# Schedule assertions for the early node blocks, and the tensor engine's wait on the vector engine's output adds in the last steps of the fast path

A Trainium2 kernel in raw Bass, reviewed for correctness before it was run.

## The reference

~~~python
import numpy as np
import jax
import jax.numpy as jnp
def _softmax(x, axis=-1):
    return jax.nn.softmax(x, axis=axis)
def _gelu(x):
    return jax.nn.gelu(x, approximate=True)
def _silu(x):
    return jax.nn.silu(x)
def _sigmoid(x):
    return jax.nn.sigmoid(x)
def _layernorm(x, axis=-1, eps=1e-05):
    m = jnp.mean(x, axis=axis, keepdims=True)
    v = jnp.var(x, axis=axis, keepdims=True)
    return (x - m) / jnp.sqrt(v + eps)
def _scatter_add(tgt, idx, src, axis=0):
    return tgt.at[idx].add(src)
def _segment_sum(src, seg, n):
    return jax.ops.segment_sum(src, seg, n)
kernel_name = 'mk_gnn_preln_d1_gnn_r8_6d69e6'
def setup_inputs(seed: int=0):
    np.random.seed(seed)
    _w = jnp.asarray
    def _rec_inputs():
        import jax
        import jax.numpy as jnp
        _gk = jax.random.key(seed)
        x = -0.0005121 + 1.001 * jax.random.normal(jax.random.fold_in(_gk, 1), (6250, 64), jnp.float32)
        src = jax.random.randint(jax.random.fold_in(_gk, 2), (200000,), 0, 6250, jnp.int32)
        dst = jnp.minimum((6250 * jax.random.uniform(jax.random.fold_in(_gk, 3), (200000,)) ** 2.0).astype(jnp.int32), 49999)
        _o = jnp.argsort(dst, stable=True)
        src = src[_o]
        dst = dst[_o]
        edge_attr_8 = -4.12889e-05 + 1 * jax.random.normal(jax.random.fold_in(_gk, 12), (200000, 8), jnp.float32)
        return (x, src, dst, edge_attr_8)
    x, src, dst, edge_attr_8 = _rec_inputs()
    def _L0_gnn_setup():
        import jax, jax.numpy as jnp
        import numpy as np
        N_NODES = 6250
        N_EDGES = 100000
        D = 64
        N_BASIS = 8
        key = jax.random.key(seed)
        ks = jax.random.split(key, 16)
        inp = {'p': jax.random.normal(ks[0], (N_NODES, D), dtype=jnp.float32), 'idx_i': jax.random.randint(ks[1], (N_EDGES,), 0, N_NODES), 'idx_j': jax.random.randint(ks[2], (N_EDGES,), 0, N_NODES), 'basis': jax.random.normal(ks[3], (N_EDGES, N_BASIS), dtype=jnp.float32), 'pp_W1': jax.random.normal(ks[4], (D, D), dtype=jnp.float32) / np.sqrt(D), 'pp_b1': jnp.zeros((D,), dtype=jnp.float32), 'pp_W2': jax.random.normal(ks[5], (D, D), dtype=jnp.float32) / np.sqrt(D), 'pp_b2': jnp.zeros((D,), dtype=jnp.float32), 'pi_W1': jax.random.normal(ks[6], (2 * D, D), dtype=jnp.float32) / np.sqrt(2 * D), 'pi_b1': jnp.zeros((D,), dtype=jnp.float32), 'pi_W2': jax.random.normal(ks[7], (D, D), dtype=jnp.float32) / np.sqrt(D), 'pi_b2': jnp.zeros((D,), dtype=jnp.float32), 'pi_W3': jax.random.normal(ks[8], (D, D * N_BASIS), dtype=jnp.float32) / np.sqrt(D), 'ii_W1': jax.random.normal(ks[9], (D, D), dtype=jnp.float32) / np.sqrt(D), 'ii_b1': jnp.zeros((D,), dtype=jnp.float32), 'ii_W2': jax.random.normal(ks[10], (D, D), dtype=jnp.float32) / np.sqrt(D), 'ii_b2': jnp.zeros((D,), dtype=jnp.float32)}
        return inp
    _L0_gnn_all = _L0_gnn_setup()
    _L0_gnn_in = {k: v for k, v in _L0_gnn_all.items() if k in ('pp_W1', 'pp_b1', 'pp_W2', 'pp_b2', 'pi_W1', 'pi_b1', 'pi_W2', 'pi_b2', 'pi_W3', 'ii_W1', 'ii_b1', 'ii_W2', 'ii_b2')}
    del _L0_gnn_all
    return {'x': x, 'src': src, 'dst': dst, 'edge_attr_8': edge_attr_8, 'L0_gnn_pp_W1': _L0_gnn_in['pp_W1'], 'L0_gnn_pp_b1': _L0_gnn_in['pp_b1'], 'L0_gnn_pp_W2': _L0_gnn_in['pp_W2'], 'L0_gnn_pp_b2': _L0_gnn_in['pp_b2'], 'L0_gnn_pi_W1': _L0_gnn_in['pi_W1'], 'L0_gnn_pi_b1': _L0_gnn_in['pi_b1'], 'L0_gnn_pi_W2': _L0_gnn_in['pi_W2'], 'L0_gnn_pi_b2': _L0_gnn_in['pi_b2'], 'L0_gnn_pi_W3': _L0_gnn_in['pi_W3'], 'L0_gnn_ii_W1': _L0_gnn_in['ii_W1'], 'L0_gnn_ii_b1': _L0_gnn_in['ii_b1'], 'L0_gnn_ii_W2': _L0_gnn_in['ii_W2'], 'L0_gnn_ii_b2': _L0_gnn_in['ii_b2']}
def reference(x, src, dst, edge_attr_8, L0_gnn_pp_W1, L0_gnn_pp_b1, L0_gnn_pp_W2, L0_gnn_pp_b2, L0_gnn_pi_W1, L0_gnn_pi_b1, L0_gnn_pi_W2, L0_gnn_pi_b2, L0_gnn_pi_W3, L0_gnn_ii_W1, L0_gnn_ii_b1, L0_gnn_ii_W2, L0_gnn_ii_b2):
    import jax
    import jax.numpy as jnp
    def _L0_gnn_ref(p, idx_i, idx_j, basis, pp_W1, pp_b1, pp_W2, pp_b2, pi_W1, pi_b1, pi_W2, pi_b2, pi_W3, ii_W1, ii_b1, ii_W2, ii_b2):
        import jax, jax.numpy as jnp
        import numpy as np
        N_NODES = 6250
        N_EDGES = 100000
        D = 64
        N_BASIS = 8
        p1 = jnp.tanh(p @ pp_W1 + pp_b1) @ pp_W2 + pp_b2
        inter = jnp.concatenate([p1[idx_i], p1[idx_j]], axis=-1)
        inter = inter @ pi_W1 + pi_b1
        inter = inter @ pi_W2 + pi_b2
        inter = inter @ pi_W3
        inter = inter.reshape(inter.shape[0], D, N_BASIS)
        i1 = jnp.einsum('ecb,eb->ec', inter, basis)
        i1 = jnp.tanh(i1 @ ii_W1 + ii_b1) @ ii_W2 + ii_b2
        out = jax.ops.segment_sum(i1, idx_j, num_segments=p1.shape[0])
        return out
    h = jnp.maximum(_layernorm(x, axis=-1), 0.0)
    x = x + _L0_gnn_ref(h, src, dst, edge_attr_8, L0_gnn_pp_W1, L0_gnn_pp_b1, L0_gnn_pp_W2, L0_gnn_pp_b2, L0_gnn_pi_W1, L0_gnn_pi_b1, L0_gnn_pi_W2, L0_gnn_pi_b2, L0_gnn_pi_W3, L0_gnn_ii_W1, L0_gnn_ii_b1, L0_gnn_ii_W2, L0_gnn_ii_b2)
    return x
_drawn_inputs = setup_inputs
def setup_inputs(seed=0):
    import zlib
    import numpy as np
    out = dict(_drawn_inputs(seed))
    spreads = {'L0_gnn_pp_b1': (0.0, 0.1),
     'L0_gnn_pp_b2': (0.0, 0.1),
     'L0_gnn_pi_b1': (0.0, 0.1),
     'L0_gnn_pi_b2': (0.0, 0.1),
     'L0_gnn_ii_b1': (0.0, 0.1),
     'L0_gnn_ii_b2': (0.0, 0.1)}
    factors = {}
    for name, (base, spread) in spreads.items():
        noise = np.random.default_rng([zlib.crc32(name.encode()), seed]).standard_normal(out[name].shape)
        drawn = base * np.exp(spread * noise) if base else spread * noise
        out[name] = jnp.asarray(drawn.astype(out[name].dtype))
    for name, factor in factors.items():
        out[name] = (out[name] * factor).astype(out[name].dtype)
    return out
~~~

## The kernel before

This version passed the check below.

Parts that the change does not touch are left out, as marked.

~~~python
from contextlib import ExitStack
import numpy as np
import concourse.bass as bass
from concourse import mybir
def program(nc, x, src, dst, edge_attr, pp_W1, pp_b1, pp_W2, pp_b2, pi_W1, pi_b1, pi_W2, pi_b2, pi_W3,
            ii_W1, ii_b1, ii_W2, ii_b2, out, u_tab, v_tab, loc_tab):
    f32, i32, u32, bf16 = mybir.dt.float32, mybir.dt.int32, mybir.dt.uint32, mybir.dt.bfloat16
    ALU, ACT, AX = mybir.AluOpType, mybir.ActivationFunctionType, mybir.AxisListType
    N, D = x.shape
    E, NB = edge_attr.shape
    P = 128
    EPS = 1e-5
    NPP = 50
    NP = N // NPP
    PAIRS = NPP // 2
    CHUNKS = [(q, min(4, PAIRS - q)) for q in range(0, PAIRS, 4)]
    NC = len(CHUNKS)
    HALF = 24
    X_CUTS = [0, 8, 24, 50]
    ON_ACT = (5, 6)
    SHARES = (slice(0, 112), slice(112, NP))
    TILES = 4
    GE = P * TILES
    FULL = E // GE
    PART = (E - FULL * GE) // TILES
    NG = FULL + 1
    RB = 4
    RQ = -(-NG // RB)
    W = P // 3
    BW = 512
    NBLK = -(-N // BW)
    F = NB * D
    FC = F // P
    NBT = TILES * NB
    QT = P // TILES
    UR = 8
    VR = 4
    HR = 4
    BR = 8
    BT = 4
    PIECE = 16
    PIECES = -(-FULL // PIECE)
    LD = 8
    UN = UR
    EARLY = N // 5 * 4
    EPP, LPP = EARLY // NP, (N - EARLY) // NP
    SLICE = 6
    Y_PER = 3
    BLOCKS = EPP + LPP - 2
    BATCHES = BLOCKS // SLICE
    LATE_G = NG - 33
    Y_STEP = LATE_G + 9
    LAST_G = NG - 7
    LAST_FROM = EARLY + (BLOCKS - EPP) * NP
    IN_LOOP = (NG - 1 - Y_STEP - 8) // Y_PER
    LOOP_END = Y_STEP // UN * UN
    TURN = NG - 4
    assert EPP * NP == EARLY and LPP * NP == N - EARLY and LPP == 10 and BLOCKS == BATCHES * SLICE
    assert Y_STEP + Y_PER * BATCHES == NG and EPP // SLICE * Y_PER + Y_STEP - 3 >= LAST_G - Y_PER and SLICE == 2 * Y_PER
    assert NP * NPP == N and PART * TILES + FULL * GE == E and F == FC * P and NG <= PIECE * PIECES
    assert 3 * NB <= QT == 32 and UN % BR == 0 and 2 * D == P and RQ <= P
    ctx = ExitStack()
    with ctx:
        def sb(name, shape, dt=f32):
            return ctx.enter_context(nc.sbuf_tensor(name, shape, dt))
        def sem(name):
            return ctx.enter_context(nc.semaphore(name))
        def sems(name, n):
            return [sem(f"{name}{i}") for i in range(n)]
        x_sb = sb("x_sb", [NP, NPP * D])
        basis = sb("basis", [P, NG * NBT])
        src_e = sb("src_e", [P, NG * TILES], i32)
        loc_e = sb("loc_e", [P, NG * TILES])
        dst_e = loc_e[:, :].bitcast(i32)
        base_row = sb("base_row", [1, NG], i32)
        acc_all = sb("acc_all", [P, NBLK * BW])
        acc = acc_all[0:D + 1, :]
        ident = sb("ident", [P, P])
        ident_b = sb("ident_b", [P, P], bf16)
        iota_f = sb("iota_f", [P, BW])
        iota_i = sb("iota_i", [P, 2], i32)
        iota_p = sb("iota_p", [P, 3])
        iota_8 = sb("iota_8", [P, 1])
        spread = sb("spread", [P, NB, D], bf16)
        g_sb = sb("g_sb", [P, FC, D])
        w_out = sb("w_out", [D + 1, D])
        z_bias = sb("z_bias", [P, 1])
        s_bias = sb("s_bias", [P, 1])
        fast = sb("fast", [1, 1], i32)
        u_rows = sb("u_rows", [P, UR, TILES, D])
        v_win = sb("v_win", [3 * W, VR, D], bf16)
        loc_bc = sb("loc_bc", [P, VR, GE], bf16)
        hot_t = sb("hot_t", [3 * W, 2, GE], bf16)
        hot = sb("hot", [P, HR, TILES, W])
        st_sb = sb("st_sb", [P, 2, GE])
        b_parts = sb("b_parts", [P, 2 * PIECE, TILES, QT], bf16)
        b_rest = sb("b_rest", [P, PIECE, TILES, NB])
        bt_sb = sb("bt_sb", [P, BR, P], bf16)
        o_sb = sb("o_sb", [P, 2, FC, GE])
        tt_sb = sb("tt_sb", [P, 2, 2 * P])
        t_sb = sb("t_sb", [P, 2, TILES, D + 1])
        idx_u = sb("idx_u", [P, TILES], i32)
        idx_v = sb("idx_v", [P, TILES], i32)
        v_rows = sb("v_rows", [P, TILES, 3, D], bf16)
        s_sb = sb("s_sb", [P, TILES, D])
        dcur = sb("dcur", [P, TILES])
        dhot = sb("dhot", [P, TILES])
        hot_blk = o_sb[:, 1, :, :]
        w1 = sb("w1", [P, P])
        b1col = sb("b1col", [P, 1])
        p2 = sb("p2", [D, D])
        iw1 = sb("iw1", [D, D])
        wraw = sb("wraw", [D, 3, D])
        w3 = sb("w3", [D, D * NB])
        wt = sb("wt", [D, 3, D])
        a12 = sb("a12", [D, 2, D])
        w3t = sb("w3t", [D, F])
        b2col = sb("b2col", [D, 1])
        pb1col = sb("pb1col", [D, 1])
        b2row = sb("b2row", [1, D])
        uvw = sb("uvw", [P, 2, P])
        stats = sb("stats", [NP, 7, NPP])
        rowst = sb("rowst", [RQ, 5, RB])
        span1 = sb("span1", [1, 4])
        ones1 = sb("ones1", [1, P])
        zero1 = sb("zero1", [P, 1])
        dst_raw = sb("dst_raw", [RQ, RB, GE], i32)
        loc_rows = sb("loc_rows", [RQ, RB, TILES, P], bf16)
        a_t = acc_all[:, 0:PAIRS * NP]
        def v_part(c):
            start = PAIRS * NP + 12 * D * c if c < 4 else 12 * D * (c - 4)
            return acc_all[0:NP, start:start + 3 * D * CHUNKS[c][1]].bitcast(bf16).rearrange(
                "p (i w d) -> p i w d", w=3, d=D)
        h_t = st_sb[:, :, 0:4 * NP]
        u_out = basis[0:NP, 8 * PIECE * NBT:8 * PIECE * NBT + NPP * D].rearrange("p (i d) -> p i d", d=D)
        v_rest = loc_bc[0:NP].rearrange("p r e -> p (r e)").bitcast(f32).rearrange("p (r i d) -> p r i d", r=2, d=D)
        node_area = o_sb[0:NP, :, :, :].rearrange("p a c e -> p (a c e)")
        xn = node_area[:, 0:NPP * D].rearrange("p (i d) -> p i d", d=D)
        bn = node_area[:, NPP * D:NPP * (D + 6)].rearrange("p (i s) -> p i s", s=6)
        spread_ps = ctx.enter_context(nc.psum_tensor("spread_ps", [P, TILES, FC * P], f32))
        bank = [spread_ps[:, i, :] for i in range(TILES)] + [
            ctx.enter_context(nc.psum_tensor(f"bank{i}", [P, 512], f32))[:, :] for i in range(TILES, 8)]
        s_ps = [bank[4][:, 0:2 * P], bank[5][:, 0:2 * P]]
        z_ps, t_ps = bank[6][:, 0:2 * P], bank[6][:, 2 * P:2 * P + TILES * D]
        seg_ps = bank[7][0:D + 1, 0:W]
        y_area = bank[7][0:NP, 2 * D:2 * D + SLICE * D]
        iota_ps = bank[7][:, D:D + W]
        pick_ps = bank[7][0:3 * W, D + W:D + W + 1]
        blk_ps = bank[7][0:D + 1, :]
        x_in = sems("x_in", len(X_CUTS) - 1)
        w1_in = sem("w1_in")
        w2_in = sem("w2_in")
        weights_in = sem("weights_in")
        padded = sem("padded")
        consts = sem("consts")
        rows_in = sem("rows_in")
        first = sem("first")
        var_made = sem("var_made")
        sq_done = sem("sq_done")
        scales = sem("scales")
        normed_v = sem("normed_v")
        normed_a = sem("normed_a")
        wprep_pe = sem("wprep_pe")
        wprep_act = sem("wprep_act")
        made = sem("made")
        ht_ps_ready = sem("ht_ps_ready")
        ht_ready = sem("ht_ready")
        a_ps_ready = sem("a_ps_ready")
        a_ready = sem("a_ready")
        u_ps_ready = sem("u_ps_ready")
        u_ready = sem("u_ready")
        u_stored = sem("u_stored")
        v_ps_ready = sem("v_ps_ready")
        v_first = sem("v_first")
        v_rested = sem("v_rested")
        v_second = sem("v_second")
        v_ready = sem("v_ready")
        v_stored = sem("v_stored")
        rows_done = sem("rows_done")
        loc_made = sem("loc_made")
        loc_stored = sem("loc_stored")
        starts_ps = sem("starts_ps")
        flag_ready = sem("flag_ready")
        base_read = sem("base_read")
        loc_ps = sem("loc_ps")
        acc_zero = sem("acc_zero")
        held = sem("held")
        ld = sems("ld", LD)
        last_in = sem("last_in")
        cols_in = sem("cols_in")
        u_in = sems("u_in", UR)
        v_in = sems("v_in", VR)
        loc_in = sems("loc_in", VR)
        part1 = sem("part1_")
        part1r = sem("part1r")
        part2 = sem("part2_")
        part3 = sem("part3_")
        loc_ready = sem("loc_ready")
        iota_ready = sem("iota_ready")
        hot_t_ready = sem("hot_t_ready")
        hot_ready = sem("hot_ready")
        s_ready = sem("s_ready")
        st_ready = sem("st_ready")
        turned = sem("turned")
        spread_ready = sem("spread_ready")
        o_ready = sem("o_ready")
        z_ready = sem("z_ready")
        tt_ready = sem("tt_ready")
        t_ps_ready = sem("t_ps_ready")
        t_ready = sem("t_ready")
        seg_ready = sem("seg_ready")
        acc_done = sem("acc_done")
        last_st = sem("last_st")
        last_o = sem("last_o")
        g_idx = sem("g_idx")
        g_rows = sem("g_rows")
        g_s = sem("g_s")
        g_ps = sem("g_ps")
        g_turned = sem("g_turned")
        g_st = sem("g_st")
        g_spread = sem("g_spread")
        g_o = sem("g_o")
        g_z = sem("g_z")
        g_tt = sem("g_tt")
        g_tps = sem("g_tps")
        g_t = sem("g_t")
        g_hot = sem("g_hot")
        g_seg = sem("g_seg")
        acc_ready = sem("acc_ready")
        y_ps = sem("y_ps")
        y_ready = sem("y_ready")
        x_again = sem("x_again")
        stored = sem("stored")
        block = ctx.enter_context(nc.Block())
        def nodes_of(c):
            q0, n = CHUNKS[c]
            return slice(2 * q0, 2 * (q0 + n)), 2 * n
        def ld_count(k):
            return 32 * (k // LD + 1)
        HALVES = (slice(0, TILES // 2), slice(TILES // 2, TILES))
        N_WEIGHTS = 8
        STEPS = range(NG + 5)
        def slices_of(b):
            return range(SLICE * b, SLICE * b + SLICE)
        def has(g):
            return 0 <= g < NG
        late_cols = slice(BLOCKS * D, NPP * D)
        def store_blocks(eng, lo, hi, some):
            blocks = out[EARLY:N, :].rearrange("(i p) d -> p i d", p=NP)
            eng.dma_start(blocks[some, lo - EPP:hi - EPP, :], x_sb[some, lo * D:hi * D].rearrange(
                "p (i d) -> p i d", d=D)).then_inc(stored, 16)
        @block.sync
        def _(sp):
            xv = x.rearrange("(p i) d -> p (i d)", i=NPP)
            for k, (lo, hi) in enumerate(zip(X_CUTS, X_CUTS[1:])):
                for some in SHARES:
                    sp.dma_start(x_sb[some, lo * D:hi * D], xv[some, lo * D:hi * D]).then_inc(x_in[k], 16)
            edges = edge_attr[0:FULL * GE, :].rearrange("(g p j) b -> p g (j b)", p=P, j=TILES)
            bv = basis[:, :].rearrange("p (g f) -> p g f", f=NBT)
# ... lines 260 to 317 left out
            def load_x():
                for some in SHARES:
                    sp.dma_start(x_sb[some, 0:EPP * D], x[0:EARLY, :].rearrange("(p i) d -> p (i d)", i=EPP)[some, :]
                                 ).then_inc(x_again, 16)
                    sp.dma_start(x_sb[some, EPP * D:].rearrange("p (i d) -> p i d", d=D),
                                 x[EARLY:N, :].rearrange("(i p) d -> p i d", p=NP)[some]).then_inc(x_again, 16)
            oe = out[0:EARLY, :].rearrange("(p i) d -> p (i d)", i=EPP)
            def store_batch(b):
                lo, hi = slices_of(b).start, slices_of(b).stop
                sp.wait_ge(y_ready, b + 1)
                for some in SHARES:
                    if lo < EPP:
                        cols = slice(lo * D, min(hi, EPP) * D)
                        sp.dma_start(oe[some, cols], x_sb[some, cols]).then_inc(stored, 16)
                    if hi > EPP:
                        store_blocks(sp, max(lo, EPP), hi, some)
            def store_rest(first):
                for b in range(first, BATCHES):
                    store_batch(b)
                sp.wait_ge(y_ready, BATCHES + 1)
                store_blocks(sp, BLOCKS, NPP, SHARES[0])
                sp.wait_ge(stored, 32 * (BATCHES + 1 + (EPP % SLICE > 0)))
            with sp.If(is_fast):
                store_v()
                for n in range(NG):
                    if has(n):
                        g = n
                        k = g // PIECE + 2
                        if g % PIECE == 0 and k < PIECES:
                            if k >= LD:
                                sp.wait_ge(part1, k - LD + 1)
# ... lines 349 to 352 left out
                        if g == PIECE // 2:
                            load_x()
                        b, r = divmod(g - Y_STEP - 8, Y_PER)
                        if r == 0 and 0 <= b < IN_LOOP:
                            store_batch(b)
                        start = sp.value_load(base_row[0:1, g:g + 1], min_val=0, max_val=N - W)
# ... lines 359 to 437 left out
        def _(act):
# ... lines 439 to 561 left out
            def store_rest():
                act.wait_ge(y_ready, BATCHES + 1)
                store_blocks(act, BLOCKS, NPP, SHARES[1])
            with act.If(is_fast):
                for n in STEPS:
                    if has(n) and n < TURN:
                        make_s(n)
                    if has(n - 2):
                        make_t(n - 2)
                    if has(n) and n >= TURN:
                        make_s(n)
                store_rest()
# ... lines 574 to 584 left out
        def _(dve):
# ... lines 586 to 677 left out
            nc.vector.tensor_reduce(out=span1[:, 0:1], in_=bank[3][0:1, 0:NG], axis=AX.X, op=ALU.max)
            nc.vector.tensor_reduce(out=span1[:, 1:2], in_=bank[2][0:1, LATE_G:NG], axis=AX.X, op=ALU.min)
            nc.vector.tensor_reduce(out=span1[:, 2:3], in_=bank[2][0:1, LAST_G:NG], axis=AX.X, op=ALU.min)
            dve.drain()
            nc.vector.tensor_scalar(span1[:, 1:2], span1[:, 1:2], float(EARLY), float(W), ALU.is_lt, ALU.mult)
# ... lines 683 to 771 left out
            def add_late():
                dve.wait_ge(y_ps, BATCHES + 1)
                nc.vector.tensor_tensor(x_sb[:, late_cols], x_sb[:, late_cols],
                                        bank[0][0:NP, 0:(NPP - BLOCKS) * D], ALU.add).then_inc(y_ready, 1)
            with dve.If(is_fast):
# ... lines 777 to 785 left out
                for n in STEPS:
                    if n == 4:
                        dve.wait_ge(acc_zero, 1)
                    if has(n - 4):
                        g = n - 4
                        start = dve.value_load(base_row[0:1, g:g + 1], min_val=LAST_FROM if g >= LAST_G else EARLY if g >= LATE_G else 0,
                                               max_val=N - W)
                        window = acc_all[0:D + 1, bass.ds(start, W)]
# ... lines 794 to 807 left out
                    if has(n - 4):
                        nc.vector.tensor_tensor(window, window, seg_ps, ALU.add).then_inc(acc_done, 1)
                    b, r = divmod(n - Y_STEP - Y_PER, Y_PER)
                    if r == 0 and 0 <= b < BATCHES:
                        dve.wait_ge(x_again, 64)
                        add_early(b)
                    k = n // PIECE + 1
                    if k < PIECES:
# ... lines 816 to 821 left out
                        if n % PIECE == 12:
                            split_third(k)
                    if n % BT == 2 and has(n + 2):
                        turn((n + 2) // BT)
                    if has(n - 1):
# ... lines 827 to 838 left out
            with dve.Else():
# ... lines 840 to 888 left out
                dve.wait_ge(x_again, 64)
                for b in range(BATCHES):
                    add_early(b)
                add_late()
        @block.tensor
        def _(pe):
            TWICE = (slice(0, D), slice(D, P))
# ... lines 896 to 916 left out
                                 stop=True).then_inc(a_ps_ready, 1)
            def layer2(c, side, to):
                q0, n = CHUNKS[c]
                for q in range(n):
                    last = nc.tensor.matmul(
                        to[0:NP, q * 2 * D:(q + 1) * 2 * D].rearrange("p (i d) -> p i d", d=D),
                        a_t[:, (q0 + q) * NP:(q0 + q + 1) * NP], uvw[:, :, side * D:(side + 1) * D],
                        start=True, stop=True)
                return last
            def u_rows_of(c):
                pe.wait_ge(a_ready, c + 1)
                if c == 0:
                    pe.wait_ge(wprep_act, 3)
                if c >= 2:
                    pe.wait_ge(u_ready, c - 1)
                layer2(c, 0, bank[4 + c % 2]).then_inc(u_ps_ready, 1)
            def v_rows_of(c):
                if c >= 4:
                    pe.wait_ge(v_rested, c - 3)
                layer2(c, 1, bank[c % 4]).then_inc(v_ps_ready, 1)
            def warm(n):
                for _ in range(n):
                    nc.tensor.matmul(bank[7][:, 0:P], ident[:], ident[:], start=True, stop=True)
            pe.wait_ge(consts, 1)
            warm(10)
            pe.wait_ge(w2_in, 48)
            for k in range(3):
                last = nc.tensor.transpose(bank[6][0:D, k * D:(k + 1) * D], wraw[:, k, :], ident[0:D, 0:D])
            last.then_inc(wprep_pe, 1)
            pe.wait_ge(wprep_act, 1)
            for k in range(2):
                last = nc.tensor.matmul(bank[6][0:D, k * D:(k + 1) * D], wt[:, 1 + k, :], p2[:], start=True,
                                        stop=True)
            last.then_inc(wprep_pe, 1)
            warm(3)
            pe.wait_ge(wprep_act, 2)
            for half in TWICE:
                last = nc.tensor.matmul(bank[6][half, 128:128 + P], wt[:, 0, :],
                                        a12[:].rearrange("p a d -> p (a d)"), start=True, stop=True)
            last.then_inc(wprep_pe, 1)
            warm(4)
            transposes(0)
            layer1(0)
            transposes(1)
            layer1(1)
            transposes(2)
            for c in range(3, NC + 2):
                if c < NC:
                    transposes(c)
                if c - 1 < NC:
                    layer1(c - 1)
                if c == 3:
                    u_rows_of(0)
                u_rows_of(c - 2)
            pe.wait_ge(rows_done, 1)
            for b in range(RB):
                n = min(RQ, NG - b * RQ)
                for r, k in ((3, 3), (2, 2)):
                    last = nc.tensor.transpose(bank[k][0:1, b * RQ:b * RQ + n], rowst[0:n, r, b:b + 1],
                                               ident[0:n, 0:n])
            last.then_inc(starts_ps, 1)
            v_rows_of(0)
            v_rows_of(1)
            pe.wait_ge(weights_in, 16 * N_WEIGHTS)
            for half in TWICE:
                const = bank[6][half, 0:1]
                nc.tensor.matmul(const, a12[:, 0, :], b2col[:], start=True, stop=False)
                nc.tensor.matmul(const, a12[:, 1, :], b2col[:], start=False, stop=False)
                nc.tensor.matmul(const, p2[:], pb1col[:], start=False, stop=False)
                nc.tensor.matmul(const, b2row[:], ones1[:, 0:1], start=False, stop=True)
            for b in range(NB):
                last = nc.tensor.transpose(bank[7][0:D, b * D:(b + 1) * D],
                                           w3[:].rearrange("k (c b) -> k b c", b=NB)[:, b, :], ident[0:D, 0:D])
            last.then_inc(wprep_pe, 1)
            pe.wait_ge(flag_ready, 1)
            pe.wait_ge(base_read, 1)
            v_rows_of(2)
            v_rows_of(3)
            pe.wait_ge(wprep_act, 4)
            for c in range(FC):
                last = nc.tensor.matmul(bank[7][:, c * D:(c + 1) * D], w3t[:, c * P:(c + 1) * P], iw1[:], start=True,
                                        stop=True)
            last.then_inc(wprep_pe, 1)
            for c in range(4, NC):
                v_rows_of(c)
            pe.wait_ge(loc_made, 1)
            pe.wait_ge(wprep_act, 5)
            pe.wait_ge(u_ready, NC)
            for a in range(TILES):
                for b in range(RB):
                    n = min(RQ, NG - b * RQ)
                    last = nc.tensor.matmul(bank[4 + a][:, b * RQ:b * RQ + n], loc_rows[0:n, b, a, :],
                                            ident_b[0:n, 0:n], start=True, stop=True)
            last.then_inc(loc_ps, 1)
            pe.wait_ge(made, 1)
            pe.wait_ge(wprep_act, 5)
            pe.wait_ge(v_rested, NC)
            is_fast = pe.value_load(fast[0:1, 0:1], min_val=0, max_val=1)
            def has_group(n, u, lag, first, last_pass):
                if first:
                    return u >= lag
                return not last_pass or n + u - lag < NG
            def sum_v(u):
                for q in range(2):
                    for j in range(2):
                        tile = 2 * q + j
                        nc.tensor.matmul(
                            s_ps[u % 2][TWICE[j], q * P:(q + 1) * P].rearrange("k (a e) -> k a e", a=TILES),
                            v_win[:, u % VR, :],
                            hot_t[:, u % 2, :].rearrange("w (a t e) -> w t a e", a=TILES, t=TILES)[:, tile],
                            start=(q == 0), stop=False)
            def place_rows(rows, r, alone):
                for q in range(2):
                    last = nc.tensor.matmul(s_ps[r][:, q * P:(q + 1) * P],
                                            rows[:, 2 * q:2 * q + 2, :].rearrange("p j k -> p (j k)"), ident[:],
                                            start=alone and q == 0, stop=(q == 1))
                return last
            def spread_basis(r):
                for c in range(FC):
                    for a in range(TILES):
                        q = slice(QT * a, QT * a + 3 * NB)
                        last = nc.tensor.matmul(spread_ps[:, a, c * P:(c + 1) * P],
                                                spread[q, 2 * c:2 * c + 2, :].rearrange("p b k -> p (b k)"),
                                                bt_sb[q, r, :], start=True, stop=True)
                return last
            def z_half(r, h):
                for c in range(FC):
                    last = nc.tensor.matmul(z_ps[h * D:(h + 1) * D, 0:2 * P], g_sb[:, c, :],
                                            o_sb[:, r, c, 2 * h * P:(2 * h + 2) * P],
                                            start=(c == 0), stop=(c == FC - 1))
                return last
            def z_group(r):
                for c in range(FC):
                    for h in range(2):
                        last = nc.tensor.matmul(z_ps[h * D:(h + 1) * D, 0:2 * P], g_sb[:, c, :],
                                                o_sb[:, r, c, 2 * h * P:(2 * h + 2) * P],
                                                start=(c == 0), stop=(c == FC - 1))
                return last
            def t_transposes(r):
                for q in range(2):
                    last = nc.tensor.transpose(t_ps[:, q * P:(q + 1) * P], tt_sb[:, r, q * P:(q + 1) * P], ident[:])
                return last
            early = acc[:, 0:EARLY].rearrange("c (p i) -> c i p", i=EPP)
            late = acc[:, EARLY:N].rearrange("c (i p) -> c i p", p=NP)
            def y_slice(to, sums):
                for part in (slice(0, D), slice(D, NP)):
                    last = nc.tensor.matmul(to[part, :], sums[:, part], w_out[:], start=True, stop=True)
                return last
            def y_early(b, r):
                i = slices_of(b)
                for k in i[2 * r:2 * r + 2]:
                    sums = early[:, k, :] if k < EPP else late[:, k - EPP, :]
                    last = y_slice(y_area[:, (k - i.start) * D:(k - i.start + 1) * D], sums)
                    if k == i.stop - 1:
                        last.then_inc(y_ps, 1)
            def y_late():
                for k in range(NPP - BLOCKS):
                    last = y_slice(bank[0][0:NP, k * D:(k + 1) * D], late[:, BLOCKS - EPP + k, :])
                last.then_inc(y_ps, 1)
            def step(n, u, first, last_pass):
                def of(lag):
                    return has_group(n, u, lag, first, last_pass)
                def seen(lag, more=0):
                    return n + (u - lag + 1 + more)
                def newest():
                    pe.wait_ge(v_in[u % VR], n * (16 // VR) + 16 * (u // VR + 1))
                    pe.wait_ge(hot_t_ready, seen(0))
                    if of(2):
                        pe.wait_ge(st_ready, seen(2))
                    sum_v(u)
                    pe.wait_ge(u_in[u], n * (64 // UR) + 64)
                    place_rows(u_rows[:, u, :, :], u % 2, False).then_inc(s_ready, 1)
                turned_step = last_pass and n + u >= TURN
                if of(0) and not turned_step:
                    newest()
                if of(1):
                    if (u - 1) % BT == 0:
                        pe.wait_ge(turned, (n >> 2) + ((u - 1) // BT + 1))
                    if of(2):
                        pe.wait_ge(o_ready, seen(2))
                    spread_basis((u - 1) % BR).then_inc(spread_ready, 1)
                if of(2):
                    pe.wait_ge(o_ready, seen(2))
                    if of(3):
                        pe.wait_ge(t_ready, seen(3))
                    if last_pass and n + u - 2 == NG - 1:
                        z_half(u % 2, 0)
                        pe.wait_ge(last_o, 1)
                        z_half(u % 2, 1).then_inc(z_ready, 1)
                    else:
                        z_group(u % 2).then_inc(z_ready, 1)
                if of(3):
                    pe.wait_ge(t_ready, seen(3))
                    if first and u == 3:
                        pe.wait_ge(hot_ready, seen(3, 1))
                    pe.wait_ge(hot_ready, seen(3))
                    if of(4):
                        pe.wait_ge(acc_done, seen(4))
                    if last_pass:
                        b, r = divmod(n + u - Y_STEP, Y_PER)
                        if r == 0 and 1 <= b <= BATCHES:
                            pe.wait_ge(y_ready, b)
                        if 0 <= b < BATCHES:
                            y_early(b, r)
                    for j in range(TILES):
                        last = nc.tensor.matmul(seg_ps, t_sb[:, (u - 3) % 2, j, :], hot[:, (u - 3) % HR, j, :],
                                                start=(j == 0), stop=(j == TILES - 1))
                    last.then_inc(seg_ready, 1)
                if of(2):
                    pe.wait_ge(tt_ready, seen(2))
                    t_transposes(u % 2).then_inc(t_ps_ready, 1)
                if of(0) and turned_step:
                    newest()
            with pe.If(is_fast):
                pe.wait_ge(loc_ready, 1)
                for u in range(UN):
                    step(0, u, True, False)
                with pe.Fori(UN, LOOP_END, UN) as n:
                    for u in range(UN):
                        step(n, u, False, False)
                for n in range(LOOP_END, NG + 5, UN):
                    for u in range(UN):
                        step(n, u, False, True)
                pe.wait_ge(acc_done, NG)
                y_late()
            with pe.Else():
                with pe.Fori(0, NG) as g:
                    pe.wait_ge(g_s, g + 1)
                    place_rows(s_sb, 0, True).then_inc(g_ps, 1)
                    pe.wait_ge(g_turned, g + 1)
                    spread_basis(0).then_inc(g_spread, 1)
                    pe.wait_ge(g_o, g + 1)
                    z_group(0).then_inc(g_z, 1)
                    pe.wait_ge(g_tt, g + 1)
                    t_transposes(0).then_inc(g_tps, 1)
                    pe.wait_ge(g_t, g + 1)
                    pe.sem_inc(held, 1)
                    with pe.Fori(0, NBLK) as blk:
                        pe.wait_ge(g_hot, g * NBLK + blk + 1)
                        for j in range(TILES):
                            last = nc.tensor.matmul(blk_ps, t_sb[:, 0, j, :], hot_blk[:, j, :],
                                                    start=(j == 0), stop=(j == TILES - 1))
                        last.then_inc(g_seg, 1)
                pe.wait_ge(acc_ready, 1)
                for b in range(BATCHES):
                    if b >= 1:
                        pe.wait_ge(y_ready, b)
                    for r in range(Y_PER):
                        y_early(b, r)
                y_late()
NAMES = ["x", "src", "dst", "edge_attr_8"] + ["L0_gnn_" + n for n in (
    "pp_W1", "pp_b1", "pp_W2", "pp_b2", "pi_W1", "pi_b1", "pi_W2", "pi_b2", "pi_W3", "ii_W1", "ii_b1", "ii_W2",
    "ii_b2")]
def kernel(**inputs):
    import concourse.bacc as bacc
    from concourse.bass_utils import run_bass_kernel_spmd
    nc = bacc.Bacc("TRN2", target_bir_lowering=False, num_devices=1)
    arrays = {n: np.ascontiguousarray(inputs[n]) for n in NAMES}
    aps = [nc.dram_tensor(n, arrays[n].shape, mybir.dt.from_np(arrays[n].dtype), kind="ExternalInput").ap()
           for n in NAMES]
    n_nodes, d = arrays["x"].shape
    f32 = mybir.dt.float32
    out = nc.dram_tensor("out", (n_nodes, d), f32, kind="ExternalOutput").ap()
    u_tab = nc.dram_tensor("u_tab", (n_nodes, d), f32).ap()
    v_tab = nc.dram_tensor("v_tab", (n_nodes, 3, d), mybir.dt.bfloat16).ap()
    loc_tab = nc.dram_tensor("loc_tab", (392, 512), mybir.dt.bfloat16).ap()
    program(nc, *aps, out, u_tab, v_tab, loc_tab)
    r = run_bass_kernel_spmd(nc, [arrays], core_ids=[0])
    return r.results[0]["out"]
~~~

## The change

The fast path starts the output projection of finished node blocks while the last edge groups are still being summed, six blocks per batch over three steps. The change states the schedule's conditions directly: a new `BLOCK_STEP` names the step at which the first late block is projected, and the assertion ties it to `LAST_G`, as `Y_STEP` is tied to `LATE_G`. It also limits the tensor engine's wait on `y_ready` to the steps that begin a new batch in `y_area`, so that no wait is made after the last batch.

~~~diff
--- before.py
+++ after.py
@@ -55,9 +55,10 @@
     IN_LOOP = (NG - 1 - Y_STEP - 8) // Y_PER
     LOOP_END = Y_STEP // UN * UN
     TURN = NG - 4
     assert EPP * NP == EARLY and LPP * NP == N - EARLY and LPP == 10 and BLOCKS == BATCHES * SLICE
-    assert Y_STEP + Y_PER * BATCHES == NG and EPP // SLICE * Y_PER + Y_STEP - 3 >= LAST_G - Y_PER and SLICE == 2 * Y_PER
+    BLOCK_STEP = Y_STEP + EPP // 2
+    assert SLICE == 2 * Y_PER and Y_STEP - 3 >= LATE_G and BLOCK_STEP - 3 >= LAST_G and Y_STEP + Y_PER * BATCHES == NG
     assert NP * NPP == N and PART * TILES + FULL * GE == E and F == FC * P and NG <= PIECE * PIECES
     assert 3 * NB <= QT == 32 and UN % BR == 0 and 2 * D == P and RQ <= P
     ctx = ExitStack()
     with ctx:
@@ -1113,9 +1114,9 @@
                     if of(4):
                         pe.wait_ge(acc_done, seen(4))
                     if last_pass:
                         b, r = divmod(n + u - Y_STEP, Y_PER)
-                        if r == 0 and 1 <= b <= BATCHES:
+                        if r == 0 and 1 <= b < BATCHES:
                             pe.wait_ge(y_ready, b)
                         if 0 <= b < BATCHES:
                             y_early(b, r)
                     for j in range(TILES):
~~~

## The check

The check is the build for the chip, then a run in the instruction-level simulator with its race detector on. The run must end, and the outputs must be finite and agree with the reference within bounds. The ways it can end:

A. it passes
B. a data race: two accesses to the same memory (SBUF, PSUM or DRAM) that nothing orders, a PSUM bank conflict among them
C. a semaphore race: a wait that different increments can meet, or an increment or clear that is not ordered with a wait and can change what the wait sees
D. deadlock or hang: instructions wait on each other for ever, whether the build finds the cycle, the simulator stops, or the run times out
E. NaN or inf turns up in an output or on the way
F. wrong values: finite, but they differ from the reference by more than the check allows
G. a read of memory that was never written or still holds another tile's data, or an access out of bounds
H. the build refuses the kernel: no space, an operand or instruction that the hardware rules do not allow, or a check of the builder such as low-precision accumulation
I. the chip stops the program with an error

## The review, before the run

**Constants.** N = 6250 and E = 200000 give NP = 125, FULL = 390, PART = 80, NG = 391, EPP = 40, LPP = 10, BLOCKS = 48 and BATCHES = 8. They also give LATE_G = 358, Y_STEP = 367, LAST_G = 384, LOOP_END = 360 and TURN = 387.

**New assertions.** `BLOCK_STEP` is 367 + 20 = 387.
- The four conditions are 6 == 6, 364 >= 358, 384 >= 384 and 367 + 24 == 391. All hold, so the build does not stop here.
- Block 40 is projected in batch 6 at r = 2, which is step 387. By then groups up to 383 are in `acc`, and groups from 384 on start at LAST_FROM = 6000 or later. Blocks 40 to 47 end at 6000, so their sums are complete.

**The narrowed wait.** `1 <= b < BATCHES` drops exactly one wait: b = 8, r = 0, step n + u = 391, `pe.wait_ge(y_ready, 8)`. No `y_early` follows at that step, so no data in `y_area` is overwritten.

The same step still writes `seg_ps` for group 388. `seg_ps` is `bank[7][0:D + 1, 0:W]` and `y_area` is `bank[7][0:NP, 2 * D:...]`. The columns are disjoint, but the bank is the same and partitions 0 to 64 are common.

**DVE side at step 391.**
- It adds group 387 from `seg_ps` and raises `acc_done` to 388.
- After that, `divmod(391 - 367 - 3, 3)` is (7, 0), so `add_early(7)` reads `y_area`. The increment of `acc_done` comes before that read.

**PE side at step 391, before the group 388 matmuls.**
- `o_ready` >= 390 covers group 389. The `has(n - 1)` block at the end of a DVE step suggests DVE step 390. The lines are left out, so this is inferred.
- `t_ready` >= 389 comes from `make_t(388)` in ACT step 390, which has no visible dependence on the last add.
- `hot_ready` >= 389 covers group 388, which should be made at an earlier DVE step.
- `acc_done` >= 388 is met by the add just before `add_early(7)`.

None of these waits implies that `add_early(7)` has finished. The PE write of bank 7 and the DVE read of bank 7 are therefore unordered. The Trainium skill's PSUM page says two engines on one bank and quadrant collide even at disjoint columns, so separate columns are no defence.

PE first does `spread_basis` and `z_group`, so in practice the vector read probably finishes earlier. That is timing and not ordering, and a race detector follows semaphores.

**Other steps.**
- For b = 1 to 7 the wait remains at step 367 + 3b, ahead of both `y_early` and the seg matmuls.
- Group 389's matmuls at step 392 need `acc_done` >= 389. DVE raises that after `add_early(7)` in program order, so only group 388 is exposed.
- Bank 6 is treated with bank care: PE waits for `t_ready` before `z_group`, although `z_ps` and `t_ps` use different columns. The old `b <= BATCHES` looks like the same care for bank 7.

**Checked and found safe.**
- `y_late` writes bank 0 after `acc_done` >= NG, by which time `spread_ps` has been consumed.
- `y_ps` and `y_ready` increments are unchanged. PE raises `y_ps`, DVE raises `y_ready`, and the stores still wait for their own counts.
- Removing this wait cannot create a deadlock.
- The slow branch is untouched.
- Shapes, dtypes and numerics are untouched. The collision concerns a read whose data is already complete, so wrong values would not be the first report.

**Least trusted place:** the seg matmuls of step 391 against `add_early(7)` on bank 7. The only way out is an ordering hidden in the left-out DVE lines, or a detector that looks at bytes only.

Chances: A 13%, B 80%, C 2%, D 1%, E 0.5%, F 1%, G 0.5%, H 1%, I 1%.

Forecast: B

## The result

The version failed with a data race.

~~~text
PsumBankConflict: PSUM bank conflict (core 0): PE WRITE(bank7) and the earlier DVE READ(bank7) both use PSUM bank 7, partitions 0-31, and nothing orders them: the earlier instruction is DVE instruction #1893 and engine PE is only synchronized with DVE instructions through #1892. Two engines may not access one 2048-byte PSUM bank within the same 32-partition quadrant at the same time, reads included and whether or not their bytes overlap (here partitions 0-124 on DVE and 0-64 on PE): the bank is one single-ported RAM per partition and the hardware does not arbitrate. On trn2 the NEFF runs to completion and NRT reports TRAINIUM_NC_ERROR_TYPE_PSUM_COLLISION (NRT_EXEC_COMPLETED_WITH_ERR, code 1004), a colliding read can return corrupted data and a colliding Activation or DVE write is mostly dropped; measured for every pairing of a PE write, an Activation read or write and a DVE read or write in one block, clean across quadrants and across banks. Order the two with a semaphore wait, or put them on different banks. (neuron-cc's scheduler fences such pairs, in a pass concourse does not run; Tile serializes the accesses to each PSUM bank.)
Prior Instruction I-27490 : DVE TensorTensor wait:S[y_ps]>=8 out=[dt.float32@x_sb_set+2688:[[3200, 125], [1, 384]]] in=[dt.float32@x_sb_set+2688:[[3200, 125], [1, 384]], dt.float32@bank7_set+128:[[512, 125], [1, 384]]] op=AluOpType.add  update:S[y_ready]++1
Current Instruction I-30318 :  PE Matmult wait:S[acc_done]>=388 out=[dt.float32@bank7_set:[[512, 65], [1, 42]]] in=[dt.float32@hot_set:[[672, 128], [1, 42]], dt.float32@t_sb_set:[[520, 128], [1, 65]]] start_tensor_calc=True stop_tensor_calc=False tile_size=(128, 128) tile_position=(0, 0) 
~~~

## The repair

A later version passed the same check. Against the failing version:

~~~diff
--- before.py
+++ after.py
@@ -1109,19 +1109,19 @@
                 if of(3):
                     pe.wait_ge(t_ready, seen(3))
                     if first and u == 3:
                         pe.wait_ge(hot_ready, seen(3, 1))
                     pe.wait_ge(hot_ready, seen(3))
                     if of(4):
                         pe.wait_ge(acc_done, seen(4))
                     if last_pass:
                         b, r = divmod(n + u - Y_STEP, Y_PER)
-                        if r == 0 and 1 <= b < BATCHES:
+                        if r == 0 and 1 <= b <= BATCHES:
                             pe.wait_ge(y_ready, b)
                         if 0 <= b < BATCHES:
                             y_early(b, r)
                     for j in range(TILES):
                         last = nc.tensor.matmul(seg_ps, t_sb[:, (u - 3) % 2, j, :], hot[:, (u - 3) % HR, j, :],
                                                 start=(j == 0), stop=(j == TILES - 1))
                     last.then_inc(seg_ready, 1)
                 if of(2):
                     pe.wait_ge(tt_ready, seen(2))
~~~

## Why

The fault is the narrowed condition `if r == 0 and 1 <= b < BATCHES:` in front of `pe.wait_ge(y_ready, b)`. It drops one wait, the one at b = 8 = `BATCHES`. With `Y_STEP` = 367 and `Y_PER` = 3 this is step n + u = 367 + 24 = 391, which the unrolled tail reaches as n = 384, u = 7.

The wait on `y_ready` has two jobs in the tail. It keeps `y_early` from overwriting `y_area` before the vector engine has read it. It also keeps the `seg_ps` matmuls later in the same step away from that read, because `seg_ps = bank[7][0:D + 1, 0:W]` and `y_area = bank[7][0:NP, 2 * D:2 * D + SLICE * D]` share bank 7. At step 391 there is no further `y_early`, so the first job is gone. The second is not, because group 388 is still summed into `seg_ps` there.

**Order of events**
- On PE, step 390 is b = 7, r = 2. `y_early` finishes the last batch and raises `y_ps` to 8.
- On DVE, step 391 does the `window` add of group 387, whose `.then_inc(acc_done, 1)` makes `acc_done` 388. Then (391 - 367 - 3) / 3 = 7 with remainder 0, so `add_early(7)` runs.
- On PE, step 391 waits for `acc_done` >= 391 - 4 + 1 = 388 and starts the `seg_ps` matmuls.

The increment PE waits for therefore comes before the DVE read in program order. The other PE waits of that step bring no later DVE instruction with them, since the tool says PE is synchronized with DVE only through #1892 and the read is #1893.

The message matches this count. The DVE instruction waits for `S[y_ps]>=8`. It reads 384 columns from `bank7_set+128` and updates `x_sb` from 2688 = 42 × 64, the first column of block 42, so it is batch 7. The PE instruction waits for `S[acc_done]>=388` and writes 42 columns of `bank7_set` on 65 partitions. It has start set, so it is the first of the four matmuls. Taking #1892 to be the add of group 387 is an inference, since the numbering is not printed against the source.

Steps before and after are covered. For b = 1 to 7 the wait is still made. At step 392 PE needs `acc_done` >= 389, which DVE raises after `add_early(7)`.

**The repair.** It has one changed line, `1 <= b <= BATCHES`, which restores `pe.wait_ge(y_ready, 8)` at step 391. The DVE instruction in the message carries `update:S[y_ready]++1`, so the eighth increment comes when its read is complete. This is a cure, because it adds a real ordering between the two accesses. It brought no deadlock: `add_early(7)` itself waits on PE for `y_ps` >= 8, which step 390 raises, and the repaired version passed the check.

`BLOCK_STEP` and the rewritten assertion have nothing to do with the fault. The repair leaves them in place and that version passes.

The evidence does not show how near in time the two accesses would come.

## On a chip

It could do harm: the Trainium skill's PSUM page says that a PE write and a VectorE read on one bank and quadrant at once raise `PSUM_COLLISION`, that the run ends with status 1004, and that the read mostly returns wrong data even at disjoint columns. Here wrong data would go into blocks 42 to 47 of the output. Nothing shown settles whether the two really overlap: the spread and z matmuls of step 391 stand before the `seg_ps` matmuls in PE's order, and no times are printed.

## The review in hindsight

The review was right, in the letter and in the place. The deciding step was to count out the one dropped wait, step 391, and then ask what else PE writes in that step instead of stopping at "no `y_early` follows". From there it set `acc_done` >= 388 against the DVE order of the `window` add and `add_early(7)`, and saw that the increment lies before the read.

It also went through `o_ready`, `t_ready` and `hot_ready` as other possible sources of order. It marked its account of `o_ready` as inferred, since the DVE lines are left out, and said only that `hot_ready` "should" come from an earlier DVE step. The tool's "only synchronized with DVE instructions through #1892" confirms that none of them helps.

It used bank and quadrant rather than columns as the unit, which is the unit the message uses.

## What to carry to other kernels

Before a wait is removed because its buffer is not written again, list everything the engine does after that point in the same PSUM bank. A wait that guards one region may be the only order for a neighbour in the bank, and disjoint columns do not help within a 32-partition quadrant. Test the last trip by itself: check whether the semaphore still waited for is raised before or after the other engine's access in program order.
